# A change to a kernel

A Trainium2 kernel in raw Bass. Each change is traced through the code before it is run; then its result is given, and at the end why.

## The inputs

From the reference program:

~~~python
kernel_name = 'mk_decoder_postln_d1_seqx_r4_a7d312'
~~~

The reference program's inputs, by name, type and shape:

~~~text
x: float32 [16, 128, 256]
ctx_1024: float32 [16, 128, 256]
L0_attn_A: float32 [64, 64]
L0_attn_Bw: float32 [64, 256]
L0_attn_Bb: float32 [64]
L0_attn_Cw: float32 [256, 64]
L0_attn_Cb: float32 [256]
L0_attn_Dw: float32 [256, 256]
L0_attn_Db: float32 [256]
L0_attn_W_ih: float32 [384, 256]
L0_attn_b_ih: float32 [384]
L0_attn_W_hh: float32 [384, 128]
L0_attn_b_hh: float32 [384]
L0_attn_proj_w: float32 [256, 128]
L0_attn_proj_b: float32 [256]
L0_attn_gate_w: float32 [2, 256]
L0_attn_gate_b: float32 [2]
L0_xattn_Wq: float32 [256, 256]
L0_xattn_Wk: float32 [256, 256]
L0_xattn_Wv: float32 [256, 256]
L0_ffn_gate_w: float32 [256, 8]
L0_ffn_gate_b: float32 [8]
L0_ffn_w1: float32 [8, 256, 1024]
L0_ffn_b1: float32 [8, 1024]
L0_ffn_w2: float32 [8, 1024, 256]
L0_ffn_b2: float32 [8, 256]
~~~

## The kernel

This version passes the check below. Parts that the changes do not touch are left out, as marked.

~~~python
from contextlib import ExitStack
import concourse.bass as bass
from concourse import mybir
F32 = mybir.dt.float32
U32 = mybir.dt.uint32
F16 = mybir.dt.float16
BF16 = mybir.dt.bfloat16
ALU = mybir.AluOpType
ACT = mybir.ActivationFunctionType
AX = mybir.AxisListType
B, N, D = 16, 128, 256
SSM, RNN = 64, 128
FF, E = 1024, 8
S = B * N
CAP = int(1.25 * S / E)
CT = -(-CAP // 128)
P = 128
ST = P // B
TILES = S // P
CH = 2 * ST
CHUNKS = N // CH
HD = D // P
# ... lines 23 to 26 left out
W_TOP = 2.0 ** 7
TINY = 1e-24
# ... lines 29 to 38 stand in the diff
_at = 0
for _name, _w in (("ident", P), ("cosq", N), ("sinq", N), ("cosk", N), ("sink", N), ("mask", N),
# ... lines 41 to 45 left out
def mk_decoder_kernel(nc, xtok, xT, ctxT, consts, AbE, BwT, CwE, DwT, W_ihT, b_rows, bsel, iota, W_hhT, projT,
                      gateT, gate_b, WqT, WkT, WvT, rgwT, rgb, w1, b1, w2, b2, out):
    x2_d = nc.dram_tensor("x2_d", (S, D), F32, kind="Internal").ap()
    ybuf = nc.dram_tensor("ybuf", (2 * S, D), F32, kind="Internal").ap()
    with ExitStack() as ctx:
        def sb(name, shape, dt=F32):
            return ctx.enter_context(nc.sbuf_tensor(name, shape, dt))
# ... lines 53 to 69 left out
        pw = sb("pw", [RNN, D])
        bz = sb("bz", [3 * 32, RNN + D])
        bzp = sb("bzp", [3 * 32, RNN + D], BF16)
        bzq = sb("bzq", [3 * 32, RNN + D], BF16)
        bst = sb("bst", [3 * 32, 512], F16)
        iota16 = sb("iota16", [P, P + E * CT], F16)
        ones16 = sb("ones16", [3 * 32, P], F16)
        gw = sb("gw", [P, HD, 2])
        gb = sb("gb", [P, 2])
        wq = sb("wq", [P, HD, D])
# ... lines 80 to 90 left out
        xfin_t = [sb(f"xfin_t{j}", [P, HD, P]) for j in range(2)]
        xres = [sb(f"xres{j}", [P, D]) for j in range(2)]
        hist = [sb(f"hist{j}", [RNN, ST * 2 * B]) for j in range(2)]
# ... lines 94 to 121 left out
        cq = sb("cq", [P, 2 * N])
        gxs = sb("gxs", [P, 2])
        s1a = sb("s1a", [P, D])
        s1b = sb("s1b", [P, D])
        st1 = sb("st1", [P, 6])
# ... lines 127 to 132 stand in the diff
        tm = sb("tm", [P, 4, 2 * P])
        wsq = tm[:, 0:HD, :]
        qr = sb("qr", [P, HD, 2 * P])
        qp = [sb(f"qp{i}", [P, HD, 2 * P], F16) for i in range(2)]
        ret = sb("ret", [P, B, CH])
        rp = [sb(f"rp{i}", [P, B, CH], F16) for i in range(2)]
# ... lines 139 to 141 left out
        mv2 = sb("mv2", [P, 2, 2])
        ve2 = sb("ve2", [P, 2])
        rs2 = sb("rs2", [P, 2])
        x2 = sb("x2", [P, TILES, D])
# ... lines 146 to 200 left out
        zero = sb("zero", [P, D])
# ... lines 202 to 207 left out
        bank = [ctx.enter_context(nc.psum_tensor(f"bank{i}", [P, 512], F32)) for i in range(8)]
        RZ = bank[0:2]
        NS = bank[2:4]
        FB = bank[4]
        QB = bank[5]
        TB = bank[6]
        SC = bank[7]
        NW = 2 * ST * B
        names = ("w_hh w_k w_v w_rec w_fin w_att w_late w_in w_sel pz_ready c_load ctx_load0 ctx_load1 ctx_load2 ctx_load3 xin0 xin1 xfin0 xfin1 xres0 xres1 "
# ... lines 217 to 225 stand in the diff
        def ev(ap):
            return ap.rearrange("p (c two) -> p c two", two=2)[:, :, 0]
        def od(ap):
            return ap.rearrange("p (c two) -> p c two", two=2)[:, :, 1]
        def k_products(i):
            return ktm if i % 2 == 0 else x2[:].rearrange("p k d -> p (k d)")[:, 0:2048].rearrange("p (a b) -> p a b", a=4)
# ... lines 232 to 241 left out
        def halves(bk):
            return bk[:, 0:2 * (P + E)].rearrange("p (h c) -> p h c", h=2)[:, :, 0:P]
# ... lines 244 to 249 left out
        def _(sp):
# ... lines 251 to 318 left out
            for r in range(3):
                sp.wait_ge(q[f"ost{r}"], 16 * len(range(r, CHUNKS, 3)))
        @block.gpsimd
        def _(pool):
            def rot_k(i):
                pool.wait_ge(q["k_mul"], 4 * (i + 1))
                t = k_products(i)
                pool.tensor_tensor(kT[:, 0, bass.ts(i, 512)], t[:, 0, :], t[:, 1, :], ALU.subtract).then_inc(q["k_rot"], 1)
                pool.tensor_tensor(kT[:, 1, bass.ts(i, 512)], t[:, 2, :], t[:, 3, :], ALU.add).then_inc(q["k_rot"], 1)
            def rstd(var, eps, out_, ready, done, scratch, n):
                pool.wait_ge(var, n)
                pool.tensor_tensor(scratch[0], scratch[1], epst[:, 0:scratch[0].shape[-1]], ALU.add).then_inc(eps, 1)
                pool.wait_ge(eps, n)
# ... lines 332 to 368 stand in the diff
            pool.wait_ge(q["init_v"], INIT_V)
# ... lines 370 to 385 stand in the diff
                w = slice(j * TILES, (j + 1) * TILES)
                pool.wait_ge(q["hi1_ready"], j + 1)
                pool.tensor_tensor(hit[:, w, :], hi1[:, w, :], con("tok").unsqueeze(2).to_broadcast([P, TILES, E * CT]),
# ... lines 389 to 393 left out
            pool.wait_ge(q["x2_st"], 16 * CHUNKS)
# ... lines 395 to 428 left out
            def rstd_3(c):
                pool.wait_ge(q["var3"], c + 1)
                pool.tensor_tensor(ng3[:, c, :], zero[:, 0:2], mv3[:, c, :, 0], ALU.subtract).then_inc(q["neg3"], 1)
                pool.tensor_tensor(ve3[:], mv3[:, c, :, 1], epst[:, 0:2], ALU.add).then_inc(q["eps3"], 1)
# ... lines 433 to 443 left out
        def _(act):
            def rec(g, j, s):
                t = CH * g + ST * j + s
                act.wait_ge(q["rz_ready"], t + 1)
                nc.scalar.activation(od(rzb[:]), RZ[j][:, s * 2 * B:(s + 1) * 2 * B], ACT.Sigmoid).then_inc(q["r_ready"], 1)
# ... lines 449 to 471 stand in the diff
            def w_square(i):
                if i == 0:
# ... lines 474 to 479 left out
                nc.scalar.activation(wsq, (wq, wk, wv)[i][:], ACT.Square, accum_out=sq[:, i:i + 1]).then_inc(q["wsqs"], 1)
            def v_out(b):
                act.wait_ge(q["v_mm"], b + 1)
                nc.scalar.copy(vt[:, b, :], v_bank(b)[:, 0:D]).then_inc(q["v_copy"], 1)
# ... lines 484 to 490 left out
            def high(piece):
                i = int(piece[1:])
                if piece[0] == "k":
                    act.wait_ge(q["k_rot"], i + 1)
                    dst, src, k = kp[0][:, i % 2, bass.ts(i // 2, 512)], kT[:, i % 2, bass.ts(i // 2, 512)], 1
                else:
# ... lines 497 to 517 stand in the diff
                        if 2 <= s < 10:
                            c_square(2 * s - 4)
# ... lines 520 to 526 stand in the diff
                        if s == 1:
                            act.wait_ge(q["scl_done"], 1)
                        for n, piece in enumerate(PIECES):
                            if HI_STEP[n] == s:
                                high(piece)
            act.dma_start(wih[:], W_ihT.rearrange("(h p) r -> p h r", p=P)).then_inc(q["w_in"], 16)
            act.dma_start(whh[:], W_hhT).then_inc(q["w_hh"], 16)
            act.dma_start(bst[:], bsel).then_inc(q["w_sel"], 16)
# ... lines 535 to 547 stand in the diff
                        act.wait_ge(q[f"w{p // 2 + 1}l{j}"], 16 * i + 16)
                    src = quarter(w1t[j], w2t[j], p)
                    if p > 1 or not (isinstance(e, int) and e == 0):
# ... lines 551 to 556 left out
            def w_high(e, j, p):
                if p == 0:
                    act.wait_ge(q["wscl_ready"], 4 * e + 1)
                nc.scalar.activation(quarter(w1p[j][0], w2p[j][0], p), quarter(w1t[j], w2t[j], p), ACT.Copy,
                                     scale=wscl[j][:, p // 2:p // 2 + 1]).then_inc(q["w_hi"], 1)
            def exponentials(part, a, b):
# ... lines 563 to 569 stand in the diff
            squares(0, 0, 0)
            exponentials(1, TILES - 4, TILES)
            squares(1, 1, 0)
            def rows_high(e, j):
                act.wait_ge(q["xtr_ready"], e + 1)
                for h in range(HD):
                    nc.scalar.copy(xp[j][0][:, h, :], bank[h][:, 0:CAP]).then_inc(q["xhi_ready"], 1)
            def hidden(e, j, f):
# ... lines 578 to 582 left out
                nc.scalar.activation(h32[:, f % 4, :], bank[2 + f % 4][:, 0:CAP], ACT.Relu,
                                     bias=b1s[j][:, f:f + 1]).then_inc(q["h32_ready"], 1)
            def expert(i, j):
# ... lines 586 to 599 left out
                for h in range(HD):
                    nc.scalar.activation(yT[:, h, :], bank[6 + h][:, 0:CAP], ACT.Identity, scale=wund[j][:],
                                         bias=b2t[:, bass.ds(e * HD + h, 1)]).then_inc(q["yT_ready"], 1)
# ... lines 603 to 610 left out
            def weighted(c):
                act.wait_ge(q[f"yl{c}"], 32)
                nc.scalar.activation(yg[c][:, 0, :], yg[c][:, 0, :], ACT.Copy, scale=wt[:, 0, 2 * c:2 * c + 1]).then_inc(q["c_w"], 1)
            weighted(0)
            weighted(1)
            for c in range(CHUNKS):
# ... lines 617 to 621 left out
                for i in range(2):
                    last = nc.scalar.activation(ot[c % 3][:, i, :], cb[(2 * c + i) % 4], ACT.Identity,
                                                bias=nm3[:, c, i:i + 1], scale=rs3[:, c, i:i + 1])
                last.then_inc(q["o_ready"], 1)
        @block.tensor
        def _(pe):
            def mm(out_, lhsT, rhs, start=True, stop=True):
# ... lines 629 to 634 stand in the diff
                mm(RZ[j][:, 0:NW], bzq[:, 0:RNN], bst[:, 0:NW], start, False)
                return mm(NS[j][:, 0:NW], bzq[:, 0:RNN], bst[:, NW:2 * NW], start, False)
            def in_half(j, h):
                for i in range(3):
                    if i < 2:
                        o = RZ[j][:, 0:NW].rearrange("p (s i b) -> p i s b", i=2, b=B)[:, i]
# ... lines 641 to 644 left out
            def in_b(j):
                in_half(j, 1).then_inc(q["in_done"], 1)
            def rec(g, j, s, first=False):
# ... lines 648 to 656 left out
                if first:
# ... lines 658 to 660 left out
                    mm(RZ[j][:, 3 * P:3 * P + 16], ones16[:], no[:, 0:16], False, False).then_inc(q["rz_ready"], 1)
                    mm(NS[j][:, NW:NW + 16], ones16[:], no[:, 0:16], False, False).then_inc(q["ns_ready"], 1)
# ... lines 663 to 669 left out
                pe.wait_ge(q["h2_done"], t + 1)
# ... lines 671 to 673 left out
            def fin_a(n, j):
                pe.wait_ge(q[f"xfin{j}"], 16 * ((n - j) // 2 + 1) if isinstance(n, int) else 8 * n + (16 - 8 * j))
                if not isinstance(n, int) or n >= 1:
# ... lines 677 to 689 stand in the diff
                    for h in range(HD):
                        last = mm(TB[:, h * 256 + j * P:h * 256 + (j + 1) * P], x1[j][:, h * P:(h + 1) * P], con("perm"))
                last.then_inc(q["x1tr_ready"], 1)
            def q_proj(c, o):
# ... lines 694 to 702 stand in the diff
                    pe.wait_ge(q["x2_ready"], 2 * c + 1)
                if part == 0:
                    pe.wait_ge(q["ql_ready"], 2 * c + 2)
                for b in range(part * B // 2, (part + 1) * B // 2):
                    for i, (x, y, h) in enumerate((x, y, h) for x, y in PAIRS for h in range(HD)):
                        last = mm(bk[:].rearrange("p (c x) -> p c x", c=2)[:, :, b * CH:(b + 1) * CH], kp[x][:, h, b * N:(b + 1) * N],
                                  twice(of_batch(qp[y][:, h, :], b)), i == 0, i == 5)
                if part == 1:
                    last.then_inc(q["sc_ready"], 1)
            def mix(c, part, drain=False):
                bk = (NS[1], RZ[1]) if drain else (QB, SC)
                if part == 0:
                    pe.wait_ge(q["rl_ready"], c + 1)
                for b in range(part * B // 2, (part + 1) * B // 2):
                    for h in range(HD):
                        for i, (x, y) in enumerate(PAIRS):
                            last = mm(bk[h][:].rearrange("p (c j b t) -> p c j b t", c=2, j=2, b=B)[:, :, :, b, :],
                                      vp[x][:, b, h * P:(h + 1) * P], twice(rp[y][:, b, :]), i == 0, i == 2)
                if part == 1:
                    last.then_inc(q["pv_ready"], 1)
            def back(c):
                pe.wait_ge(q["res_ready"], 2 * c + 2)
                for j, bk in enumerate((QB, SC)):
                    for h in range(HD):
                        last = mm(bk[:, h * P:h * P + P + E], sT[:, h, j * P:(j + 1) * P], rgi[:, h, :], h == 0, h == 1)
                last.then_inc(q["back_ready"], 1)
# ... lines 729 to 736 left out
            def v_mm(b):
# ... lines 738 to 741 left out
                elif b > 0:
                    pe.wait_ge(q["v_copy"], b if b < V_EARLY else b - 1)
                for h in range(HD):
                    last = mm(v_bank(b)[:, 0:D], ctxb[:, h, b * N:(b + 1) * N], wv[:, h, :], h == 0, h == 1)
                last.then_inc(q["v_mm"], 1)
            def sums():
# ... lines 748 to 761 stand in the diff
                        pe.wait_ge(q["wsplit"], 2)
# ... lines 763 to 802 stand in the diff
                            pe.wait_ge(q["w_k"], 16)
                        if s == 1:
# ... lines 805 to 807 left out
                        if s in V_FIRST:
# ... lines 809 to 815 stand in the diff
                        if s == 15:
                            pe.wait_ge(q["kv_lo"], 16)
            no = zero[:].bitcast(F16)[0:3 * 32, :]
            pe.wait_ge(q["pz_ready"], 2)
            for i in range(PE_WARM):
                mm(SC[:], ones16[:], no)
# ... lines 822 to 826 left out
            in_b(0)
            pe.wait_ge(q["bsplit"], 4)
            pe.wait_ge(q["w_sel"], 32)
# ... lines 830 to 849 stand in the diff
            q_proj(c, 1)
            mix(c - 1, 1)
            scores(c, 0, True)
            scores(c, 1, True)
            back(c - 1)
            mix(c, 0, True)
            mix(c, 1, True)
            pe.wait_ge(q["x2_ready"], 2 * c + 1)
            back(c)
            pe.wait_ge(q["rt"], RT_CUM)
# ... lines 860 to 862 left out
            last.then_inc(q["rmm"], 1)
            def norms(e, j, bk=1):
                pe.wait_ge(q["wsq_ready"], 5 * e + 5)
                mm(bank[bk][:, 384:390], ones[:], wsum2[j][:].rearrange("p w k -> p (w k)")).then_inc(q["wnsum"], 1)
# ... lines 867 to 946 left out
        def _(dve):
            def rec(g, j, s):
# ... lines 949 to 952 left out
                nc.vector.tensor_tensor_scan(ub[:], rzb[:, 0:2 * B], NS[j][:, s * 32:s * 32 + 32], 0.0,
                                             ALU.mult, ALU.add).then_inc(q["npre_ready"], 1)
                nc.vector.tensor_scalar(ev(mb[:]), od(rzb[:, 2 * B:4 * B]), hneg[:, 0:1], hup[:, 0:1], ALU.mult, ALU.add)
                nc.vector.tensor_tensor(od(mb[:]), od(rzb[:, 2 * B:4 * B]), h_of(pj, ps), ALU.mult).then_inc(q["zh_ready"], 1)
# ... lines 957 to 961 left out
                nc.vector.tensor_tensor_scan(h1[:], nb[:], mb[:], 0.0, ALU.mult, ALU.add).then_inc(q["h1_done"], 1)
                nc.vector.tensor_tensor_scan(hist[j][:, s * 32:(s + 1) * 32], nb[:], mb[:], 0.0, ALU.mult, ALU.add).then_inc(q["hist_done"], 1)
                dve.wait_ge(q["hist_done"], t + 1)
                nc.vector.tensor_tensor(h2[:], h_of(j, s), od(h1[:]), ALU.subtract).then_inc(q["h2_done"], 1)
# ... lines 966 to 975 stand in the diff
                nc.vector.bn_stats(st1[:], s1b[:]).then_inc(q["stat1"], 1)
                dve.wait_ge(q["init_v"], INIT_V)
                dve.wait_ge(q["stat1"], n + 1)
                nc.vector.bn_aggr(mv1[:], st1[:]).then_inc(q["var1"], 1)
# ... lines 980 to 992 stand in the diff
                    nc.vector.tensor_tensor(qp[1][:, h, :], qr[:, h, :], qp[0][:, h, :], ALU.subtract).then_inc(q["ql_ready"], 1)
            def ret_low(c):
                dve.wait_ge(q["rh_ready"], c + 1)
                nc.vector.tensor_tensor(rp[1][:], ret[:], rp[0][:], ALU.subtract).then_inc(q["rl_ready"], 1)
            def decay(c, bk=SC):
                dve.wait_ge(q["sc_ready"], c + 1)
                m = con("mask")[:, bass.ts(c, CH)].unsqueeze(1).to_broadcast([P, B, CH])
                nc.vector.tensor_tensor(ret[:], bk[:, 0:B * CH].rearrange("p (b t) -> p b t", t=CH), m,
                                        ALU.mult).then_inc(q["ret_ready"], 1)
            def residual(c, h, bk=(QB, SC)):
                if h == 0:
                    dve.wait_ge(q["x1R_ready"], c + 1)
                    dve.wait_ge(q["pv_ready"], c + 1)
                nc.vector.scalar_tensor_tensor(sT[:, h, :], bk[h][:, 0:256], und[:, 2:3], x1R[:, h, :],
                                               ALU.mult, ALU.add).then_inc(q["res_ready"], 1)
            def stats_2(c):
                dve.wait_ge(q["back_ready"], c + 1)
                for i, bk in enumerate((QB, SC)):
                    for h in range(HD):
                        last = nc.vector.bn_stats(st2[:, i, h, :], halves(bk)[:, h, :])
                last.then_inc(q["stat2"], 1)
            def var_2(c):
                dve.wait_ge(q["init_v"], INIT_V)
                dve.wait_ge(q["stat2"], c + 1)
                for i in range(2):
                    last = nc.vector.bn_aggr(mv2[:, i, :], st2[:, i, :, :])
                last.then_inc(q["var2"], 1)
            def logits(c, j):
                if j == 0:
                    dve.wait_ge(q["rstd2"], c + 1)
                bk = (QB, SC)[j]
                nc.vector.scalar_tensor_tensor(lg[:, bass.ds(2 * c + j, 1), :].rearrange("p o e -> p (o e)"), bk[:, P:P + E], rs2[:, j:j + 1],
                                               rgbt[:], ALU.mult, ALU.add).then_inc(q["lg_ready"], 1)
            def norm_2(c, j):
                bk = (QB, SC)[j]
                nc.vector.tensor_scalar(x2[:, bass.ds(2 * c + j, 1), :].rearrange("p o (h d) -> p (o h) d", h=HD), halves(bk), mv2[:, j, 0:1],
                                        rs2[:, j:j + 1], ALU.subtract, ALU.mult).then_inc(q["x2_ready"], 1)
# ... lines 1030 to 1050 left out
                nc.vector.tensor_scalar(nrm[:], nrm[:], TINY, None, ALU.max).then_inc(q["nrm_done"], 1)
# ... lines 1052 to 1055 left out
            def tables():
                dve.wait_ge(q["scl_done"], 1)
                nc.vector.tensor_scalar(cq[:], cst[:, CC["cosq"][0]:CC["sinq"][1]], scl[:, 0:1], None, ALU.mult).then_inc(q["scl_done"], 1)
# ... lines 1059 to 1063 left out
            def low(n):
                i = int(PIECES[n][1:])
                dve.wait_ge(q["kv_hi"], n + 1)
                if PIECES[n][0] == "k":
                    w = bass.ts(i // 2, 512)
                    dst, src, first, k = kp[1][:, i % 2, w], kT[:, i % 2, w], kp[0][:, i % 2, w], 1
                else:
# ... lines 1071 to 1077 stand in the diff
                        if s == 0:
# ... lines 1079 to 1110 stand in the diff
                        if s == 10:
                            dve.wait_ge(q["w_fin"], 16 * 5)
# ... lines 1113 to 1124 stand in the diff
                                low(n)
            nc.vector.memset(ones16[:], 1.0).then_inc(q["pz_ready"], 1)
            nc.vector.memset(zero[:], 0.0).then_inc(q["pz_ready"], 1)
            nc.vector.memset(rzb[:], 0.0).then_inc(q["init_v"], 1)
            nc.vector.memset(nb[:], 0.0).then_inc(q["init_v"], 1)
            nc.vector.memset(hist[1][:], 0.0).then_inc(q["init_v"], 1)
# ... lines 1131 to 1138 left out
            nc.vector.tensor_tensor(bzr, bz[:], bzp[:], ALU.subtract).then_inc(q["bsplit"], 1)
            nc.vector.tensor_copy(bzq[0:32, :], bzp[0:32, :])
            dve.wait_ge(q["bsplit"], 2)
            nc.vector.tensor_copy(bzq[64:96, :], bzr[64:96, :]).then_inc(q["bsplit"], 1)
            nc.vector.tensor_copy(bzq[32:64, :], bzr[32:64, :])
            dve.wait_ge(q["bsplit"], 3)
            nc.vector.tensor_tensor(bzq[64:96, :], bzr[64:96, :], bzq[64:96, :], ALU.subtract).then_inc(q["bsplit"], 1)
# ... lines 1146 to 1155 left out
            nc.vector.scalar_tensor_tensor(whp[1][:], whh[:], hdown[:, 0:1], whp[0][:], ALU.mult, ALU.subtract).then_inc(q["wsplit"], 1)
            dve.wait_ge(q["init_p"], INIT_P)
            nc.vector.memset(h1[:], 0.0).then_inc(q["h1_done"], 1)
# ... lines 1159 to 1168 stand in the diff
            fuse(n, 1, 0)
            fuse(n, 1, 1)
            decay(c - 1)
            stats_1(n)
            norm_1(n, 1)
            step = [0]
            def then(ins):
                step[0] += 1
                ins.then_inc(q["rt"], 1)
                dve.wait_ge(q["rt"], step[0])
            def soften(a, b, part):
                def bk(ap):
                    return ap.unsqueeze(2).to_broadcast([P, b - a, E])
                t = slice(a, b)
                dve.wait_ge(q["lg_ready"], b)
# ... lines 1184 to 1186 left out
                dve.wait_ge(q["ract"], part + 1)
# ... lines 1188 to 1360 left out
def _constants():
# ... lines 1362 to 1372 left out
    scale = base[None, :].astype(np.float64) ** (pos[:, None] / 512.0)
# ... lines 1374 to 1446 left out
~~~

## The check

Each version is built for the chip and then run in the instruction-level simulator with its race detector on. The run must end, and the outputs must be finite and agree with the reference within bounds. A version can fail by a data race, a semaphore race, a deadlock, NaN or inf, wrong values, a read of memory that it has not written, or a refusal by the build. The simulator fills memory that was never written with NaN and refuses most reads of bytes that still belong to an earlier tile.

## Change 1, to the kernel above

~~~diff
--- before.py
+++ after.py
@@ -29,10 +29,10 @@
 PAIRS = ((0, 0), (1, 0), (0, 1))
 V_FIRST = (1, 3, 9, 11)
 V_EARLY = len(V_FIRST)
-V_SLOTS = (2, 4, 6, 7, 9, 11)
+V_SLOTS = (2, 4, 6, 7, 10, 11)
 PIECES = ("k0", "k1", "k2", "k3", "k4", "k5", "v0", "v1", "k6", "v2", "k7", "v3", "v4", "v5", "v6", "v7")
 HI_STEP = (1, 1, 2, 2, 3, 3, 4, 5, 5, 6, 8, 8, 9, 10, 12, 13)
-LO_STEP = (2, 3, 4, 5, 6, 6, 7, 7, 8, 8, 9, 9, 10, 13, 13, 14)
+LO_STEP = (2, 3, 4, 5, 6, 6, 7, 7, 8, 8, 11, 11, 11, 13, 13, 14)
 RET_DOWN = 2.0 ** -8
 PE_WARM = 6
 CC = {}
@@ -127,6 +127,10 @@
         mv1 = sb("mv1", [P, 2])
         ve1 = sb("ve1", [P, 1])
         rs1 = sb("rs1", [P, 1])
+        ng1 = sb("ng1", [P, 1])
+        nm1 = sb("nm1", [P, 1])
+        ng2 = sb("ng2", [P, 2])
+        nm2 = sb("nm2", [P, 2])
         x1 = [sb(f"x1_{j}", [P, D]) for j in range(2)]
         x1T = sb("x1T", [P, HD, 2 * P])
         x1R = sb("x1R", [P, HD, 2 * P])
@@ -217,9 +221,9 @@
                  "init_v init_p hscale wsplit pw_ready bsplit k_mm k_mul k_rot v_mm v_copy wsqs csqs nsum cguard nrm_done inv_done scl_done gcent "
                  "kv_hi kv_lo "
                  "in_done rz_ready ns_ready r_ready sg_ready npre_ready n_ready zh_ready h1_done hist_done h2_done hs_done "
-                 "fin_ready gx_ready fuse_a fuse_b stat1 var1 eps1 rstd1 x1_ready x1tr_ready x1T_ready x1R_ready "
+                 "gate_ready fin_ready gx_ready fuse_a fuse_b stat1 var1 eps1 neg1 pow1 rstd1 shift1 x1_ready x1tr_ready x1T_ready x1R_ready "
                  "q_ready qmul_ready qr_ready qh_ready ql_ready sc_ready ret_ready rh_ready rl_ready pv_ready res_ready back_ready "
-                 "stat2 var2 eps2 rstd2 lg_ready x2_ready rt ract rmm "
+                 "stat2 var2 eps2 neg2 rstd2 shift2 lg_ready x2_ready rt ract rmm "
                  "zrow x2_st hi_ready hi1_ready hit_ready ws_ready ix_ready imm imm_read gix_ready xe0 xe1 w1l0 w1l1 w2l0 w2l1 xtr_ready xhi_ready xlo_ready h_mm h32_ready h_hi h_lo y_mm wsq_ready wnsum wnrm_ready winv_ready wscl_ready w_hi w_lo yT_ready ytr_ready yt_ready yst0 yst1 "
                  "yl0 yl1 yl2 yl3 yl4 yl5 yl6 yl7 c_w c_even c_odd c_b stat3 var3 eps3 neg3 pow3 rstd3 o_ready ost0 ost1 ost2")
         q = {n: sem(n) for n in names.split()}
@@ -332,37 +336,52 @@
                 pool.tensor_tensor(out_, scratch[0], mhalf[:, 0:scratch[0].shape[-1]], ALU.pow).then_inc(done, 1)
             def rstd_1(n):
                 rstd(q["var1"], q["eps1"], rs1[:], None, q["rstd1"], (ve1[:], mv1[:, 1:2]), n + 1)
-            def rot_q(c):
-                for h, op in enumerate((ALU.subtract, ALU.add)):
-                    pool.wait_ge(q["qmul_ready"], 2 * c + h + 1)
-                    pool.tensor_tensor(qr[:, h, :], tm[:, 2 * h, :], tm[:, 2 * h + 1, :], op).then_inc(q["qr_ready"], 1)
-            def q_low(c):
-                for h in range(HD):
-                    pool.wait_ge(q["qh_ready"], 2 * c + h + 1)
-                    pool.tensor_tensor(qp[1][:, h, :], qr[:, h, :], qp[0][:, h, :], ALU.subtract).then_inc(q["ql_ready"], 1)
-            def ret_low(c):
-                pool.wait_ge(q["rh_ready"], c + 1)
-                pool.tensor_tensor(rp[1][:], ret[:], rp[0][:], ALU.subtract).then_inc(q["rl_ready"], 1)
+            def rot_q(c, h):
+                pool.wait_ge(q["qmul_ready"], 2 * c + 2)
+                op = (ALU.subtract, ALU.add)[h]
+                pool.tensor_tensor(qr[:, h, :], tm[:, 2 * h, :], tm[:, 2 * h + 1, :], op).then_inc(q["qr_ready"], 1)
+            def q_low(c, h):
+                pool.wait_ge(q["qh_ready"], 2 * c + h + 1)
+                pool.tensor_tensor(qp[1][:, h, :], qr[:, h, :], qp[0][:, h, :], ALU.subtract).then_inc(q["ql_ready"], 1)
             def rstd_2(c):
                 rstd(q["var2"], q["eps2"], rs2[:], None, q["rstd2"], (ve2[:], mv2[:, :, 1]), c + 1)
-            def iteration(g, A, M):
-                if A:
-                    rstd_1(2 * g - 2)
-                    if not M:
-                        rot_k(3)
-                    rstd_1(2 * g - 1)
-                if A and not M:
-                    for i in range(8):
-                        pool.dma_start(ybuf[i * 4 * P:(i + 1) * 4 * P, :].rearrange("(k p) d -> p k d", p=P),
-                                       zero[:].unsqueeze(1).to_broadcast([P, 4, D])).then_inc(q["zrow"], 16)
-                if M:
-                    ret_low(g - 2)
-                if A:
-                    rot_q(g - 1)
-                if M:
-                    rstd_2(g - 2)
-                if A:
-                    q_low(g - 1)
+            def shift_1(g):
+                pool.tensor_tensor(ng1[:], zero[:, 0:1], mv1[:, 0:1], ALU.subtract).then_inc(q["neg1"], 1)
+                pool.wait_ge(q["neg1"], g - 1)
+                pool.wait_ge(q["rstd1"], 2 * g - 1)
+                pool.tensor_tensor(nm1[:], ng1[:], rs1[:], ALU.mult).then_inc(q["shift1"], 1)
+            def shift_2(c):
+                pool.tensor_tensor(ng2[:], zero[:, 0:2], mv2[:, :, 0], ALU.subtract).then_inc(q["neg2"], 1)
+                pool.wait_ge(q["neg2"], c + 1)
+                pool.wait_ge(q["rstd2"], c + 1)
+                pool.tensor_tensor(nm2[:], ng2[:], rs2[:], ALU.mult).then_inc(q["shift2"], 1)
+            def behind(g, s):
+                pool.wait_ge(q["h2_done"], CH * g + s + 2)
+            def iteration(g):
+                rstd_1(2 * g - 2)
+                shift_1(g)
+                rstd_1(2 * g - 1)
+                behind(g, 11)
+                rot_q(g - 1, 0)
+                behind(g, 12)
+                rot_q(g - 1, 1)
+                behind(g, 13)
+                q_low(g - 1, 0)
+                rstd_2(g - 2)
+                shift_2(g - 2)
+                behind(g, 14)
+                q_low(g - 1, 1)
+            def second():
+                rstd_1(0)
+                rot_k(3)
+                rstd_1(1)
+                for i in range(8):
+                    pool.dma_start(ybuf[i * 4 * P:(i + 1) * 4 * P, :].rearrange("(k p) d -> p k d", p=P),
+                                   zero[:].unsqueeze(1).to_broadcast([P, 4, D])).then_inc(q["zrow"], 16)
+                for h in range(HD):
+                    rot_q(0, h)
+                for h in range(HD):
+                    q_low(0, h)
             pool.memset(ones[:], 1.0).then_inc(q["init_p"], 1)
             pool.memset(mhalf[:], -0.5).then_inc(q["init_p"], 1)
             pool.memset(epst[:], EPS).then_inc(q["init_p"], 1)
@@ -370,16 +389,15 @@
             pool.wait_ge(q["init_p"], INIT_P)
             for i in range(3):
                 rot_k(i)
-            iteration(0, False, False)
             pool.wait_ge(q["nrm_done"], 1)
             pool.tensor_tensor(inv[:], nrm[:], mhalf[:], ALU.pow).then_inc(q["inv_done"], 1)
-            iteration(1, True, False)
+            second()
             with pool.Fori(2, CHUNKS) as g:
-                iteration(g, True, True)
+                iteration(g)
             rstd_1(TILES - 2)
             rstd_1(TILES - 1)
-            ret_low(CHUNKS - 2)
-            rot_q(CHUNKS - 1)
+            for h in range(HD):
+                rot_q(CHUNKS - 1, h)
             rstd_2(CHUNKS - 2)
             rstd_2(CHUNKS - 1)
             for j in range(2):
@@ -449,23 +467,30 @@
                 nc.scalar.activation(sgb[:], RZ[j][0:SSM, NW + s * B:NW + (s + 1) * B], ACT.Sigmoid).then_inc(q["sg_ready"], 1)
                 act.wait_ge(q["npre_ready"], t + 1)
                 nc.scalar.activation(od(nb[:]), od(ub[:]), ACT.Tanh).then_inc(q["n_ready"], 1)
-            def gates(n):
-                act.wait_ge(q["fin_ready"], n + 1)
+            def gates(n, j):
+                act.wait_ge(q["gate_ready"], n + 1)
                 for i in range(2):
-                    nc.scalar.activation(gxs[:, i:i + 1], TB[:, i:i + 1], ACT.Sigmoid, bias=gb[:, i:i + 1]).then_inc(q["gx_ready"], 1)
-            def x1T_copy(c):
+                    nc.scalar.activation(gxs[:, i:i + 1], RZ[j][:, 3 * P + i:3 * P + i + 1], ACT.Sigmoid, bias=gb[:, i:i + 1]).then_inc(q["gx_ready"], 1)
+            def x1T_copy(c, h):
                 act.wait_ge(q["x1tr_ready"], c + 1)
-                for h in range(HD):
-                    nc.scalar.copy(x1T[:, h, :], TB[:, h * 256:(h + 1) * 256]).then_inc(q["x1T_ready"], 1)
+                nc.scalar.copy(x1T[:, h, :], TB[:, h * 256:(h + 1) * 256]).then_inc(q["x1T_ready"], 1)
             def x1R_copy(c, first=False):
                 act.wait_ge(q["x1T_ready"], 2 * c + 2)
                 if not first:
                     act.wait_ge(q["res_ready"], 2 * c)
                 nc.scalar.copy(x1R[:], x1T[:]).then_inc(q["x1R_ready"], 1)
-            def q_high(c):
-                for h in range(HD):
-                    act.wait_ge(q["qr_ready"], 2 * c + h + 1)
-                    nc.scalar.copy(qp[0][:, h, :], qr[:, h, :]).then_inc(q["qh_ready"], 1)
+            def q_high(c, h):
+                act.wait_ge(q["qr_ready"], 2 * c + h + 1)
+                nc.scalar.copy(qp[0][:, h, :], qr[:, h, :]).then_inc(q["qh_ready"], 1)
+            def norm_1(g):
+                act.wait_ge(q["shift1"], g - 1)
+                nc.scalar.activation(x1[0][:], s1b[:], ACT.Identity, bias=nm1[:], scale=rs1[:]).then_inc(q["x1_ready"], 1)
+            def norm_2(c, j):
+                if j == 0:
+                    act.wait_ge(q["shift2"], c + 1)
+                    act.wait_ge(q["lg_ready"], 2 * c + 2)
+                nc.scalar.activation(x2[:, bass.ds(2 * c + j, 1), :].rearrange("p o (h d) -> p (o h) d", h=HD), halves((QB, SC)[j]), ACT.Identity,
+                                     bias=nm2[:, j:j + 1], scale=rs2[:, j:j + 1]).then_inc(q["x2_ready"], 1)
             def ret_high(c):
                 act.wait_ge(q["ret_ready"], c + 1)
                 nc.scalar.copy(rp[0][:], ret[:]).then_inc(q["rh_ready"], 1)
@@ -497,21 +522,43 @@
                     act.wait_ge(q["v_copy"], 2 * i + 2)
                     dst, src, k = vp[0][:, 2 * i:2 * i + 2, :], vt[:, 2 * i:2 * i + 2, :], 2
                 nc.scalar.activation(dst, src, ACT.Copy, scale=scl[:, k:k + 1]).then_inc(q["kv_hi"], 1)
-            def iteration(g, A, M):
+            def iteration(g):
+                for s in range(CH):
+                    rec(g, s // ST, s % ST)
+                    if s == 1:
+                        gates(2 * g - 1, 1)
+                    if s == 2:
+                        norm_1(g)
+                    if s == 6:
+                        ret_high(g - 2)
+                        x1T_copy(g - 1, 0)
+                    if s == 7:
+                        x1T_copy(g - 1, 1)
+                    if s == 12:
+                        x1R_copy(g - 1)
+                    if s == 13:
+                        q_high(g - 1, 0)
+                        gates(2 * g, 0)
+                    if s == 14:
+                        q_high(g - 1, 1)
+                    if s == 15:
+                        norm_2(g - 2, 0)
+                        norm_2(g - 2, 1)
+            def early(g, A):
                 for s in range(CH):
                     rec(g, s // ST, s % ST)
                     if A and s == 1:
-                        gates(2 * g - 1)
-                    if M and s == 6:
-                        ret_high(g - 2)
+                        gates(2 * g - 1, 1)
                     if A and s == 7:
-                        x1T_copy(g - 1)
+                        x1T_copy(g - 1, 0)
+                        x1T_copy(g - 1, 1)
                     if A and s == 11:
-                        x1R_copy(g - 1, not M)
+                        x1R_copy(g - 1, True)
                     if s == 13:
-                        gates(2 * g)
+                        gates(2 * g, 0)
                     if A and s == 14:
-                        q_high(g - 1)
+                        q_high(g - 1, 0)
+                        q_high(g - 1, 1)
                     if not A:
                         if s in V_FIRST:
                             v_out(V_FIRST.index(s))
@@ -520,7 +567,7 @@
                             c_square(2 * s - 3)
                         if 10 <= s < 13:
                             w_square(s - 10)
-                    elif not M:
+                    else:
                         if s in V_SLOTS:
                             for b in range(2):
                                 v_out(V_EARLY + 2 * V_SLOTS.index(s) + b)
@@ -535,13 +582,14 @@
             act.wait_ge(q["init_v"], INIT_V)
             act.wait_ge(q["init_p"], INIT_P)
             nc.scalar.activation(warm[:], epst[:, 0:1], ACT.Sigmoid)
-            iteration(0, False, False)
-            iteration(1, True, False)
+            early(0, False)
+            early(1, True)
             with act.Fori(2, CHUNKS) as g:
-                iteration(g, True, True)
-            gates(TILES - 1)
+                iteration(g)
+            gates(TILES - 1, 1)
             ret_high(CHUNKS - 2)
-            x1T_copy(CHUNKS - 1)
+            x1T_copy(CHUNKS - 1, 0)
+            x1T_copy(CHUNKS - 1, 1)
             def squares(e, j, i):
                 for p in range(4):
                     if p % 2 == 0:
@@ -563,7 +611,8 @@
                 act.wait_ge(q["rt"], RT_EXP[part])
                 nc.scalar.activation(pe_[:, a:b, :], pe_[:, a:b, :], ACT.Exp).then_inc(q["ract"], 1)
             exponentials(0, 0, TILES - 4)
-            q_high(CHUNKS - 1)
+            q_high(CHUNKS - 1, 0)
+            q_high(CHUNKS - 1, 1)
             x1R_copy(CHUNKS - 1)
             ret_high(CHUNKS - 1)
             act.wait_ge(q["w_late"], 80)
@@ -629,6 +678,8 @@
                 return nc.tensor.matmul(out_, lhsT, rhs, start=start, stop=stop, skip_group_check=True)
             def in_a(n, j):
                 pe.wait_ge(q[f"xin{j}"], 16 * ((n - j) // 2 + 1) if isinstance(n, int) else 8 * n + (16 - 8 * j))
+                if not isinstance(n, int) or n >= 2:
+                    pe.wait_ge(q["gx_ready"], 2 * n - 2)
                 in_bias(j)
                 in_half(j, 0)
             def in_bias(j, start=True):
@@ -677,13 +728,13 @@
                     pe.wait_ge(q["fuse_b"], n)
                 mm(FB[:, 0:D], hsb[j][:], cwe[:], True, False)
                 mm(FB[:, 0:D], xfin_t[j][:, 0, :], dw[:, 0, :], False, False)
-                mm(FB[:, D:2 * D], ones16[:], bzq[:, RNN:RNN + D], False, False)
+                for h in range(HD):
+                    last = mm(RZ[j][:, 3 * P:3 * P + 2], xfin_t[j][:, h, :], gw[:, h, :], h == 0, h == 1)
+                last.then_inc(q["gate_ready"], 1)
             def fin_b(n, j):
                 mm(FB[:, 0:D], xfin_t[j][:, 1, :], dw[:, 1, :], False, True)
-                mm(FB[:, D:2 * D], od(hist[j][:]), pw[:], False, True)
-                for h in range(HD):
-                    last = mm(TB[:, 0:2], xfin_t[j][:, h, :], gw[:, h, :], h == 0, h == 1)
-                last.then_inc(q["fin_ready"], 1)
+                mm(FB[:, D:2 * D], ones16[:], bzq[:, RNN:RNN + D], False, False)
+                mm(FB[:, D:2 * D], od(hist[j][:]), pw[:], False, True).then_inc(q["fin_ready"], 1)
             def x1_tr(c):
                 pe.wait_ge(q["x1_ready"], 2 * c + 2)
                 for j in range(2):
@@ -694,9 +745,8 @@
                 if o == 0:
                     pe.wait_ge(q["x1T_ready"], 2 * c + 2)
                 for h in range(HD):
-                    last = mm(TB[:, o * 256:(o + 1) * 256], wq[:, h, o * P:(o + 1) * P], x1T[:, h, :], h == 0, h == 1)
-                if o == 1:
-                    last.then_inc(q["q_ready"], 1)
+                    last = mm((TB, FB)[o][:, 0:256], wq[:, h, o * P:(o + 1) * P], x1T[:, h, :], h == 0, h == 1)
+                last.then_inc(q["q_ready"], 1)
             def scores(c, part, drain=False):
                 bk = NS[0] if drain else SC
                 if part == 0 and not drain:
@@ -748,14 +798,44 @@
                 pe.wait_ge(q["wsqs"], 3)
                 pe.wait_ge(q["csqs"], HD * B)
                 pe.wait_ge(q["w_late"], 80)
-                pe.wait_ge(q["gx_ready"], 2)
+                pe.wait_ge(q["v_copy"], V_EARLY)
                 mm(TB[:, 64:67], ones[:], sq[:, 0:3])
                 for h in range(HD):
                     mm(TB[:, 96:96 + B], ones[:], sq[:, 3 + h * B:3 + (h + 1) * B], h == 0, h == 1)
                 for h in range(HD):
                     last = mm(TB[:, 72:72 + E], ones[:], rgw[:, h, :], h == 0, h == 1)
                 last.then_inc(q["nsum"], 1)
-            def iteration(g, A, M, has_next):
+            def iteration(g, has_next):
+                for s in range(CH):
+                    rec(g, s // ST, s % ST)
+                    if s == 0:
+                        fin_a(2 * g - 1, 1)
+                    if s == 1:
+                        fin_b(2 * g - 1, 1)
+                    if s in (2, 3):
+                        scores(g - 2, s - 2)
+                    if s == 4:
+                        in_a(2 * g + 1, 1)
+                    if s == 5:
+                        x1_tr(g - 1)
+                    if s == 6:
+                        in_b(1)
+                    if s in (7, 10):
+                        mix(g - 2, (s - 7) // 3)
+                    if s in (8, 9):
+                        q_proj(g - 1, s - 8)
+                    if s == 11:
+                        pe.wait_ge(q["qmul_ready"], 2 * g)
+                        fin_a(2 * g, 0)
+                    if s == 12:
+                        back(g - 2)
+                    if s == 13:
+                        fin_b(2 * g, 0)
+                    if has_next and s == 14:
+                        in_a(2 * g + 2, 0)
+                    if has_next and s == 15:
+                        in_b(0)
+            def early(g, A):
                 for s in range(CH):
                     rec(g, s // ST, s % ST, not A and s == 0)
                     if not A and s == 0:
@@ -763,40 +843,29 @@
                     if A and s == 0:
                         fin_a(2 * g - 1, 1)
                     if A and s == 1:
-                        pe.wait_ge(q["gx_ready"], 4 * g - 2)
-                        if not M:
-                            pe.wait_ge(q["gcent"], 1)
-                            pe.wait_ge(q["nrm_done"], 1)
+                        pe.wait_ge(q["gcent"], 1)
+                        pe.wait_ge(q["nrm_done"], 1)
                         fin_b(2 * g - 1, 1)
-                    if M and s in (2, 4):
-                        scores(g - 2, (s - 2) // 2)
                     if s == 3:
                         in_a(2 * g + 1, 1)
                     if s == 5:
                         in_b(1)
                     if A and s == 6:
-                        pe.wait_ge(q["gx_ready"], 4 * g)
                         x1_tr(g - 1)
-                    if M and s in (7, 9):
-                        mix(g - 2, (s - 7) // 2)
-                    if A and s in (8, 10):
-                        q_proj(g - 1, (s - 8) // 2)
-                    if M and s == 11:
-                        back(g - 2)
+                    if A and s in (8, 9):
+                        q_proj(g - 1, s - 8)
                     if s == 12:
                         if not A:
                             pe.wait_ge(q["w_fin"], 16 * 5)
                             pe.wait_ge(q["pw_ready"], 1)
+                        else:
+                            pe.wait_ge(q["qmul_ready"], 2 * g)
                         fin_a(2 * g, 0)
                     if s == 13:
-                        if A:
-                            pe.wait_ge(q["qmul_ready"], 2 * g)
-                        else:
-                            pe.wait_ge(q["v_copy"], V_EARLY)
                         fin_b(2 * g, 0)
-                    if has_next and s == 14:
+                    if s == 14:
                         in_a(2 * g + 2, 0)
-                    if has_next and s == 15:
+                    if s == 15:
                         in_b(0)
                     if not A:
                         if s == 0:
@@ -809,7 +878,7 @@
                             v_mm(V_FIRST.index(s))
                         if s == 15:
                             sums()
-                    elif not M:
+                    else:
                         if s in V_SLOTS:
                             for b in range(2):
                                 v_mm(V_EARLY + 2 * V_SLOTS.index(s) + b)
@@ -830,20 +899,19 @@
             pe.wait_ge(q["init_v"], INIT_V)
             pe.wait_ge(q["init_p"], INIT_P)
             in_bias(0, False)
-            iteration(0, False, False, True)
-            iteration(1, True, False, True)
+            early(0, False)
+            early(1, True)
             with pe.Fori(2, CHUNKS - 1) as g:
-                iteration(g, True, True, True)
-            iteration(CHUNKS - 1, True, True, False)
+                iteration(g, True)
+            iteration(CHUNKS - 1, False)
             c = CHUNKS - 1
             pe.wait_ge(q["hs_done"], N + 1)
             pe.wait_ge(q["h2_done"], N + 1)
             fin_a(TILES - 1, 1)
-            pe.wait_ge(q["gx_ready"], 2 * TILES - 2)
             fin_b(TILES - 1, 1)
             scores(c - 1, 0)
             scores(c - 1, 1)
-            pe.wait_ge(q["gx_ready"], 2 * TILES)
+            pe.wait_ge(q["qmul_ready"], 2 * c)
             x1_tr(c)
             mix(c - 1, 0)
             q_proj(c, 0)
@@ -966,10 +1034,13 @@
             def fuse(n, j, part):
                 if part == 0:
                     dve.wait_ge(q["gx_ready"], 2 * n + 2)
+                    dve.wait_ge(q["fin_ready"], n + 1)
                     dve.wait_ge(q[f"xres{j}"], 16 * ((n - j) // 2 + 1) if isinstance(n, int) else 8 * n + (16 - 8 * j))
                     nc.vector.scalar_tensor_tensor(s1a[:], FB[:, 0:D], gxs[:, 0:1], xres[j][:], ALU.mult, ALU.add).then_inc(q["fuse_a"], 1)
                 else:
                     dve.wait_ge(q["fuse_a"], n + 1)
+                    if not isinstance(n, int):
+                        dve.wait_ge(q["x1_ready"], n)
                     nc.vector.scalar_tensor_tensor(s1b[:], FB[:, D:2 * D], gxs[:, 1:2], s1a[:], ALU.mult, ALU.add).then_inc(q["fuse_b"], 1)
             def stats_1(n):
                 dve.wait_ge(q["fuse_b"], n + 1)
@@ -980,13 +1051,17 @@
             def norm_1(n, j):
                 dve.wait_ge(q["rstd1"], n + 1)
                 nc.vector.tensor_scalar(x1[j][:], s1b[:], mv1[:, 0:1], rs1[:], ALU.subtract, ALU.mult).then_inc(q["x1_ready"], 1)
-            def rotate(c, h):
-                dve.wait_ge(q["q_ready"], c + 1)
-                for i, (half, w) in enumerate(((0, 0), (1, 1)) if h == 0 else ((1, 0), (0, 1))):
-                    tab = cq[:, bass.ds(c * CH + w * N, CH)].rearrange("p (j t) -> p j t", j=2).unsqueeze(2).to_broadcast([P, 2, B, ST])
-                    last = nc.vector.tensor_tensor(tm[:, 2 * h + i, :].rearrange("p (j b t) -> p j b t", j=2, b=B),
-                                                   TB[:, half * 256:(half + 1) * 256].rearrange("p (j b t) -> p j b t", j=2, b=B), tab, ALU.mult)
-                last.then_inc(q["qmul_ready"], 1)
+            def turn(c, o, i):
+                dve.wait_ge(q["q_ready"], 2 * c + o + 1)
+                n, w = ((0, 0), (2, 1), (3, 0), (1, 1))[2 * o + i]
+                tab = cq[:, bass.ds(c * CH + w * N, CH)].rearrange("p (j t) -> p j t", j=2).unsqueeze(2).to_broadcast([P, 2, B, ST])
+                last = nc.vector.tensor_tensor(tm[:, n, :].rearrange("p (j b t) -> p j b t", j=2, b=B),
+                                               (TB, FB)[o][:, 0:256].rearrange("p (j b t) -> p j b t", j=2, b=B), tab, ALU.mult)
+                if i == 1:
+                    last.then_inc(q["qmul_ready"], 1)
+            def rotate(c, o):
+                for i in range(2):
+                    turn(c, o, i)
             def q_low(c):
                 for h in range(HD):
                     dve.wait_ge(q["qh_ready"], 2 * c + h + 1)
@@ -1071,7 +1146,41 @@
                     w = slice(2 * i, 2 * i + 2)
                     dst, src, first, k = vp[1][:, w, :], vt[:, w, :], vp[0][:, w, :], 2
                 nc.vector.scalar_tensor_tensor(dst, src, scl[:, k:k + 1], first, ALU.mult, ALU.subtract).then_inc(q["kv_lo"], 1)
-            def iteration(g, A, M):
+            def iteration(g):
+                for s in range(CH):
+                    rec(g, s // ST, s % ST)
+                    if s == 0:
+                        stats_1(2 * g - 2)
+                    if s in (1, 2):
+                        fuse(2 * g - 1, 1, s - 1)
+                    if s == 3:
+                        stats_1(2 * g - 1)
+                    if s == 4:
+                        norm_1(2 * g - 1, 1)
+                    if s == 5:
+                        decay(g - 2)
+                    if s == 6:
+                        ret_low(g - 2)
+                    if s == 8:
+                        turn(g - 1, 0, 0)
+                    if s == 9:
+                        turn(g - 1, 0, 1)
+                        turn(g - 1, 1, 0)
+                    if s == 10:
+                        turn(g - 1, 1, 1)
+                        residual(g - 2, 0)
+                    if s == 11:
+                        residual(g - 2, 1)
+                    if s == 12:
+                        stats_2(g - 2)
+                    if s == 13:
+                        var_2(g - 2)
+                    if s in (13, 14):
+                        fuse(2 * g, 0, s - 13)
+                    if s == 15:
+                        logits(g - 2, 0)
+                        logits(g - 2, 1)
+            def early(g, A):
                 for s in range(CH):
                     rec(g, s // ST, s % ST)
                     if A:
@@ -1079,32 +1188,16 @@
                             stats_1(2 * g - 2)
                         if s == 1:
                             norm_1(2 * g - 2, 0)
-                        if s == 2:
-                            fuse(2 * g - 1, 1, 0)
-                        if s == 3:
-                            fuse(2 * g - 1, 1, 1)
-                    if A:
+                        if s in (2, 3):
+                            fuse(2 * g - 1, 1, s - 2)
                         if s == 4:
                             stats_1(2 * g - 1)
                         if s == 5:
                             norm_1(2 * g - 1, 1)
-                    if M:
-                        if s == 5:
-                            decay(g - 2)
-                        if s == 10:
-                            residual(g - 2, 0)
-                            residual(g - 2, 1)
-                    if A and s in (11, 12):
-                        rotate(g - 1, s - 11)
-                    if M:
-                        if s == 13:
-                            stats_2(g - 2)
-                            var_2(g - 2)
+                        if s in (9, 10):
+                            rotate(g - 1, s - 9)
                     if s in (14, 15):
                         fuse(2 * g, 0, s - 14)
-                        if M:
-                            logits(g - 2, s - 14)
-                            norm_2(g - 2, s - 14)
                     if not A:
                         if s >= 1:
                             k_rotate(s - 1)
@@ -1113,12 +1206,12 @@
                             nc.vector.tensor_scalar(pw[:], pw[:], hdown[:, 0:1], None, ALU.mult).then_inc(q["pw_ready"], 1)
                         if s == 15:
                             norms()
-                    elif not M:
+                    else:
                         if s == 0:
                             k_rotate(15)
                         if s == 1:
                             scales()
-                        if s == 10:
+                        if s == 8:
                             tables()
                         for n in range(len(PIECES)):
                             if LO_STEP[n] == s:
@@ -1159,10 +1252,10 @@
             nc.vector.memset(h2[:], 0.0).then_inc(q["h2_done"], 1)
             nc.vector.memset(mb[:], 0.0).then_inc(q["hs_done"], 1)
             nc.vector.memset(st2[:], 0.0).then_inc(q["x2_ready"], 1)
-            iteration(0, False, False)
-            iteration(1, True, False)
+            early(0, False)
+            early(1, True)
             with dve.Fori(2, CHUNKS) as g:
-                iteration(g, True, True)
+                iteration(g)
             n, c = TILES - 1, CHUNKS - 1
             stats_1(n - 1)
             norm_1(n - 1, 0)
~~~

### Trace

1. Hunks in order.
- Constants: a V slot moves 9→10, and three low pieces move to step 11.
- Buffers: ng1, nm1, ng2, nm2 are new and tiny. Semaphores: gate_ready, neg1, pow1, shift1, neg2, shift2 are new.
- Pool: `ret_low` is deleted; rot_q and q_low are split by h; shift_1, shift_2 and `behind` are added. The tail drops `ret_low(CHUNKS - 2)`.
- ACT: gates read RZ[j] columns 384:386; x1T_copy and q_high are split; norm_1 (even tiles) and norm_2 move here inside the loop.
- PE: the gate product goes to RZ[j], the FB bias goes to fin_b, and q_proj o=1 goes to FB. `in_a` waits gx_ready, and the steps are rescheduled.
- DVE: `turn` replaces the rotate body, loop ret_low comes here, norm_2 leaves the loop, and the fuse waits change.

2. Sizes: CH=16, CHUNKS=8, TILES=16. Does the gate product, with `h == 0` as start, destroy live sums in RZ[j]? By the Trainium skill's PSUM page, a starting matmul clears the written bits of its whole bank. fin_a(2g-1,1) runs at s=0, when RZ[1] is finished. fin_a(2g,0) runs at s=11, past step 7, so RZ[0] is finished. Columns 384:386 lie past NW+128=384. The refill waits `q["gx_ready"], 2 * n - 2`: for n=2g+1 this is 4g, exactly the count after gates(2g-1). For n=2g+2 it is 4g+2, the count after gates(2g). No live sum is lost.

3. gxs could be overwritten under fuse(n-1), since gates no longer wait fin_ready. gate_ready n+1 comes from fin_a(n), which first waits `q["fuse_b"], n`. That closes it. fuse itself now waits `fin_ready` n+1 for FB.

4. FB: q_proj(g-1,1) at s=9 clears and writes columns 0:256. Its chain x1T_ready ← x1tr_ready ← x1_ready 2g ← fuse_b(2g-1) shows that the fused values were already read. fin_a(2g,0) then waits qmul_ready 2g, the last turn of c=g-1. In fin_b the bias is non-starting into columns whose bits fin_a cleared, so it overwrites, and the hist product adds to it.

5. turn's index: o=0 gives tm[0]=q0·cos and tm[2]=q0·sin; o=1 gives tm[3]=q1·cos and tm[1]=q1·sin. rot_q computes tm0-tm1 and tm2+tm3, both after qmul_ready 2c+2. The values match the old ones.

6. Even-tile norm on ACT. At g=2, Pool shift_1 waits neg1 1 and rstd1 3, and ACT waits shift1 1. DVE `fuse(3,...)` part 1 waits x1_ready 3, which is that ACT increment (0, 1, 2 normalised). This protects s1b. stats_1(3) follows on DVE, so mv1, and rs1 through var1, are protected as well. ACT and DVE increments of x1_ready alternate in a closed chain. A middle trip g=4 asks for 7, then reaches 8 by DVE's norm_1(7).

7. norm_2 on ACT: it waits shift2 c+1 and lg_ready 2c+2, so DVE logits and ACT do not read SC or QB together. scores(c) waits x2_ready 2c+1, i.e. memset plus two per earlier c. At c=6 that is 13, all of ACT's twelve plus one. mv2, rs2 and nm2 are rewritten only behind that chain. Rot_k(3)'s read of x2 precedes shift_2 in Pool order and is kept apart from ACT's write through qr_ready, the scores and the x2 chain.

8. Could `behind` stall a loop trip? h2_done starts at 1 and is t+2 after step t; `CH * g + s + 2` means step s has finished. The behind(11) and (12) waits feed rot_q, whose results ACT takes at s=13 and 14. behind(13) feeds rstd_2 and shift_2, which need var_2 of DVE s=13; ACT uses them at s=15. PE fin_b at s=13 needs back at s=12, which needs residual at s=10 and 11. No cycle is found in the loop.

9. rl_ready. Inside the loop DVE runs `ret_low(g - 2)` at s=6 for g=2..7, covering c=0..5: rl_ready ends at 6. decay at s=5 and ACT's ret_high at s=6 supply it on each trip.

10. Drain, c=7. PE runs `scores(c - 1, 0)`, `scores(c - 1, 1)`, `x1_tr(c)`, then `mix(c - 1, 0)`, which waits `q["rl_ready"], c + 1` with c=6: value 7. Who gives the seventh increment? Before the change it was Pool's `ret_low(CHUNKS - 2)`. That line is removed, and the Pool function with it. ACT still does `ret_high(CHUNKS - 2)`. DVE's printed tail is stats_1, norm_1, two fuses, `decay(c - 1)`, stats_1, norm_1, and no hunk adds a ret_low after it.

11. Could the unprinted DVE tail (after line 1188) already hold ret_low(6)? Those lines are untouched. In the passing version Pool wrote rp[1] for chunk 6. A second DVE write of the same rp[1], placed ahead of every DVE wait that stands behind mix(6), would have had nothing ordering it against Pool's write: each would wait only rh_ready 7. The race detector would have refused that version. The DVE function was there before, so its hidden use is the final chunk, ret_low(7).

12. Can that final call release mix(6)? It waits rh_ready 8, from `ret_high(CHUNKS - 1)`, which waits ret_ready 8, from decay(7), which waits sc_ready 8. PE issues scores(7) only after `mix(c - 1, 1)`. PE stands at rl_ready 7 with value 6, while DVE and ACT stand behind PE: a closed cycle.

13. Remaining tail: the x1_tr(7) guard qmul_ready 14 is met by turn of c=6, and gx_ready is no longer needed since gates left TB. The moved V slots and low pieces keep one order across PE, ACT and DVE; v_bank's definition is unprinted.

14. Weighing: the loop's new accesses close, the riskiest being the starting gate product in RZ[j], which PE issues after that bank is finished and before its refill. The drain lost its only producer of rl_ready 7, on every schedule. The run should stop in the drain with PE waiting in mix(6). What doubt remains lies in the unprinted DVE tail.

Verdict before the run: it deadlocks (chance of passing: 12 in 100).

### Result

The version deadlocked.

~~~text
DeadlockException: Deadlock detected!
simulate(): machine quiescent with 57 timeline(s) still parked — deadlock:
  core 0 I-1173: parked on SemWait { wait: SyncWait { sync_type: semaphore, id: 172, ant_name: Some("qr_ready"), wait_mode: sem_ge_imm, wait_value: Some(15), wait_reg: None }, receive_overhead_ns: 8 }
  core 0 I-167: parked on SemWait { wait: SyncWait { sync_type: semaphore, id: 189, ant_name: Some("x2_ready"), wait_mode: sem_ge_imm, wait_value: Some(15), wait_reg: None }, receive_overhead_ns: 0 }
  core 0 I-3254: parked on SemWait { wait: SyncWait { sync_type: semaphore, id: 178, ant_name: Some("rl_ready"), wait_mode: sem_ge_imm, wait_value: Some(7), wait_reg: None }, receive_overhead_ns: 29 }
[cut]
~~~

## Trying a fix

Steps 10 to 12 found it: the uncut `rl_ready` line, `wait_value: Some(7)`, is `mix(c - 1, 0)` with c=6 lacking its seventh increment. The repair must split chunk 6 on DVE, where the loop's `ret_low` moved, between `decay(c - 1)` and the final chunk's decay.

~~~diff
--- before.py
+++ after.py
@@ -1263,4 +1263,5 @@
             fuse(n, 1, 1)
             decay(c - 1)
+            ret_low(c - 1)
             stats_1(n)
             norm_1(n, 1)
~~~

ACT's `ret_high(CHUNKS - 2)` needs only `decay(c - 1)` and precedes `x1T_copy`, so rh_ready reaches 7 without the parked PE and the new call raises rl_ready to 7. The earlier reads of rp[1] ended before pv_ready 6, which DVE's `residual` awaited; the next write of ret, decay(7), waits sc_ready 8, and PE issues scores(7) only behind mix(6)'s wait for rl_ready 7. The main risk is a count or race in the left-out DVE tail that the deadlock hid, such as its use of the new q_ready counts. Chance of passing: 86 in 100.

The patched version passed the check.

The run confirms that the seventh increment was missing and that the drain behind it ends; the patched version was not run on a chip. The patch cures the fault: chunk 6's low half is computed, not only signalled. DVE's `stats_1(n)` now queues behind ACT's `ret_high(CHUNKS - 2)`, an overlap given up. Pool's old place should serve too with its function restored (not run), taking back part of the move, so the try's "must" is too strong. No run tested the other hunks singly.

## Why change 1 failed

The rule is counting what can come before the wait: a wait for 7 that only six increments can precede is never met, whatever the schedule. The left-out DVE call for chunk 7, which `mix(c, 0, True)` needs, would raise the count too, but by step 12 it stands behind this wait. Before change 1, Pool's loop supplied chunks 0 to 5 and `ret_low(CHUNKS - 2)` in its tail supplied chunk 6. The change moved the loop's calls and dropped the tail's. A chip would hang too (not run), since no engine can produce the seventh count before that wait.

The trace in hindsight. The forecast before the first run was right. Steps 9, 10 and 12 decided it, and all three hold. Step 11 rested on left-out DVE tail lines, inferring from the passing kernel that no hidden ret_low(6) existed; the deadlock and the one-line repair bear that out. Step 13 left `v_bank` open as unprinted; the patched version keeps the moved slots and passes, so the check met no fault there. The trace named no second fault, and none showed.

To carry over. When a helper moves from one engine to another in a pipelined loop, list its calls in the loop and in the drain separately, and count, for each wait on its semaphore, the increments that can come before that wait.
